# A change to a kernel

A Trainium2 kernel in raw Bass. Each change is traced through the code before it is run; then its result is given, and at the end why.

## The inputs

The reference program's inputs, by name, type and shape:

~~~text
x: float32 [16, 112, 256]
ctx_1024: float32 [16, 375, 256]
mask_Bx1xSxS2_ff1: float32 [16, 1, 112, 375]
g_xattn: float32 [2]
g_ffn: float32 [2]
L0_xattn_Wq: float32 [256, 1024]
L0_xattn_Wk: float32 [256, 1024]
L0_xattn_Wv: float32 [256, 1024]
L0_xattn_Wo: float32 [1024, 256]
L0_xattn_bo: float32 [256]
L0_ffn_w_gate: float32 [768, 256]
L0_ffn_w_up: float32 [768, 256]
L0_ffn_w_down: float32 [256, 768]
L1_xattn_wq_w: float32 [256, 256]
L1_xattn_wq_b: float32 [256]
L1_xattn_wk_w: float32 [256, 256]
L1_xattn_wk_b: float32 [256]
L1_xattn_wv_w: float32 [256, 256]
L1_xattn_wv_b: float32 [256]
L1_xattn_wo_w: float32 [256, 256]
L1_xattn_wo_b: float32 [256]
L1_ffn_norm_weight: float32 [256]
L1_ffn_router_w: float32 [8, 256]
L1_ffn_sw1: float32 [256, 1024]
L1_ffn_sb1: float32 [1024]
L1_ffn_sw2: float32 [1024, 256]
L1_ffn_sb2: float32 [256]
L1_ffn_ew1: float32 [8, 256, 1024]
L1_ffn_eb1: float32 [8, 1024]
L1_ffn_ew2: float32 [8, 1024, 256]
L1_ffn_eb2: float32 [8, 256]
~~~

## The kernel

This version passes the check below. Parts that the changes do not touch are left out, as marked.

~~~python
import concourse.bass as bass
from concourse import mybir
from contextlib import ExitStack
F32 = mybir.dt.float32
F16 = mybir.dt.float16
U32 = mybir.dt.uint32
I32 = mybir.dt.int32
ALU = mybir.AluOpType
ACT = mybir.ActivationFunctionType
AX = mybir.AxisListType
B, S, D, NC = 16, 112, 256, 375
T = B * S
KD = D // 128
NKV, KV = 3, 125
H = 16
DH0, DH1 = 64, 16
IN0 = H * DH0
CK0 = IN0 // 128
FF0 = 768
OC0 = FF0 // 128
FF1 = 1024
HC1 = FF1 // 128
# ... lines 23 to 28 stand in the diff
NCH = WN // CH
QBLK = 32
TG = 4
NG = B // TG
GW = TG * S
NP = H // 2
WS = 32.0
MAGIC = 12582912.0
QMAX = 32767.0
UQ = 65536.0
def wait(eng, sem, n):
    if not (isinstance(n, int) and n <= 0):
        eng.wait_ge(sem, n)
class Chain:
    def __init__(self, eng, sem):
        self.eng, self.sem, self.n = eng, sem, 0
    def __call__(self, instruction):
        self.n += 1
        instruction.then_inc(self.sem, 1)
        self.eng.wait_ge(self.sem, self.n)
def make_allocators(nc, ctx):
    def sb(name, shape, dt=F32):
        return ctx.enter_context(nc.sbuf_tensor(name, shape, dt))
    def ps(name, shape, dt=F32):
        return ctx.enter_context(nc.psum_tensor(name, shape, dt))
    def sem(name):
        return ctx.enter_context(nc.semaphore(name))
    return sb, ps, sem
# ... lines 57 to 62 left out
def setup_phase(nc, A, x_res, ident32, ident16, gates, x_in, g_in):
    with ExitStack() as ctx:
        sb, ps, sem = make_allocators(nc, ctx)
        zeroed, made = sem("id_zeroed"), sem("id_made")
        block = ctx.enter_context(nc.Block())
        @block.sync
        def _(sp):
            sp.dma_start(x_res[:], A["x"].rearrange("(t p) d -> p t d", p=S)).then_inc(x_in, 16)
# ... lines 71 to 73 left out
        def _(pool):
            for m in (ident32, ident16):
                nc.gpsimd.memset(m[:], 0.0).then_inc(zeroed, 1)
            pool.wait_ge(zeroed, 2)
            for m in (ident32, ident16):
                nc.gpsimd.affine_select(out=m[:], in_=m[:], compare_op=ALU.not_equal, fill=1.0, base=0,
                                        pattern=[[-1, 128]], channel_multiplier=1).then_inc(made, 1)
def norm_phase(nc, tag, x_res, ident32, xh, xl, n_out=None, rms_w=None, quant=None, weights=((), 0), start=None,
               quantiser=None):
    with ExitStack() as ctx:
        sb, ps, sem = make_allocators(nc, ctx)
# ... lines 85 to 95 left out
        SB = 3
        stage = sb(f"{tag}_stage", [128, SB, stage_cols]) if loads else None
        arrived = [sem(f"{tag}_w_in{i}") for i in range(SB)]
        scaled, w_hi, w_lo, rms_in, tanh_done = (sem(f"{tag}_{n}") for n in (
            "scaled", "w_hi", "w_lo", "rms_in", "tanh_done"))
        chain, var_ready, std_ready = sem(f"{tag}_chain"), sem(f"{tag}_var_ready"), sem(f"{tag}_std_ready")
        xn_ready, transposed, hi_done, lo_done = (sem(f"{tag}_{n}") for n in
                                                  ("xn_ready", "transposed", "hi_done", "lo_done"))
        amax_part, amax_all = sem(f"{tag}_amax_part"), sem(f"{tag}_amax_all")
        norms = 1 if rms_w is None else 2
        if quantiser is not None:
            quantiser.allocate(sb, ps, sem)
        block = ctx.enter_context(nc.Block())
        @block.sync
        def _(sp):
# ... lines 111 to 114 left out
            for i, (src, hi, lo) in enumerate(loads):
                wait(sp, w_lo, i - (SB - 1))
                sp.dma_start(stage[:, i % SB, 0:hi.free_size()].rearrange("p (a b) -> p a b", a=src.shape[1]),
                             src).then_inc(arrived[i % SB], 16)
        @block.vector
        def _(dve):
# ... lines 121 to 146 left out
            statistics(x_res, 1e-5, False)
            for t in range(B):
                last = nc.vector.tensor_scalar(xn[:, t, :], x_res[:, t, :], mv[:, t, 0:1], rstd[:, t:t + 1],
# ... lines 150 to 159 left out
            if quant is not None:
                link(last)
                nc.vector.tensor_reduce(amax[0:S, 0:1], xn[:], AX.XY, ALU.max,
# ... lines 163 to 169 left out
            for j in range(NG * KD):
                g, k = j // KD, j % KD
                dve.wait_ge(hi_done, j + 1)
                nc.vector.tensor_tensor(xl[:, k, g * GW:(g + 1) * GW], tp[:, j % 4, 0:GW],
                                        xh[:, k, g * GW:(g + 1) * GW], ALU.subtract).then_inc(lo_done, 1)
# ... lines 175 to 177 left out
        def _(pool):
            for i, (src, hi, lo) in enumerate(loads):
                pool.wait_ge(w_hi, i + 1)
                nc.gpsimd.tensor_tensor(lo, stage[:, i % SB, 0:hi.free_size()], hi, ALU.subtract).then_inc(w_lo, 1)
            if quant is not None:
                quantiser.divide(pool)
                pool.wait_ge(amax_part, 1)
                nc.gpsimd.partition_all_reduce(amax[:, 1:2], amax[:, 0:1], 128,
                                               bass.bass_isa.ReduceOp.max).then_inc(amax_all, 1)
                quantiser.multiply(pool)
        @block.scalar
        def _(act):
            def split(i):
                src, hi, lo = loads[i]
                st = stage[:, i % SB, 0:hi.free_size()]
                act.wait_ge(arrived[i % SB], 16 * (i // SB + 1))
# ... lines 194 to 206 left out
            if start is not None:
                _, g_in, gates, tanh_g = start
                act.wait_ge(g_in, 32)
                nc.scalar.activation(tanh_g[:], gates[:], ACT.Tanh).then_inc(tanh_done, 1)
            for j in range(NG * KD):
                g, k = j // KD, j % KD
                act.wait_ge(transposed, j + 1)
                nc.scalar.activation(xh[:, k, g * GW:(g + 1) * GW], tp[:, j % 4, 0:GW],
# ... lines 215 to 218 left out
        def _(pe):
            for j in range(NG * KD):
# ... lines 221 to 224 left out
                for i in range(TG):
                    last = nc.tensor.transpose(tp[:, j % 4, i * S:(i + 1) * S],
                                               xn[:, g * TG + i, k * 128:(k + 1) * 128], ident32[0:S, 0:S])
# ... lines 228 to 232 left out
def products(nc, out, pairs):
    n = len(pairs)
    for i, (wh, wl, mh, ml) in enumerate(pairs):
        nc.tensor.matmul(out, wh, mh, start=(i == 0), stop=False)
        nc.tensor.matmul(out, wh, ml, start=False, stop=False)
        last = nc.tensor.matmul(out, wl, mh, start=False, stop=(i == n - 1))
    return last
def attention0_phase(nc, A, x_res, xh, xl, ident32, tanh_g, ctx16, start):
    SC = float(DH0) ** -0.5 / (WS * WS)
    PW = 384
    with ExitStack() as ctx:
        sb, ps, sem = make_allocators(nc, ctx)
        wq, wk, wv = (sb(f"a0_{n}", [128, 2, KD, IN0], F16) for n in ("wq", "wk", "wv"))
        wo = sb("a0_wo", [128, 2, CK0, D], F16)
        norm_phase(nc, "n0", x_res, ident32, xh, xl, start=start, weights=([
# ... lines 248 to 275 left out
        (ctx_in, bo_in, zeroed, ctx_hi, ctx_lo, scored, max_ready, exp_done,
         p_transposed, pt_hi, pt_lo, pv_done, job_done, job_hi, job_lo,
         o_ready, chain, bo_scaled, bo_added, ctx_kept) = (sem(f"a0_{n}") for n in names)
# ... lines 279 to 313 left out
        def _(pe):
            def project(name, b, bank):
# ... lines 316 to 327 left out
                elif name[0] == "Q":
                    for i in range(4):
                        p = 4 * int(name[1]) + i
                        last = products(nc, ps_j[:, bank, i * S:(i + 1) * S], [
                            (wq[:, 0, k, p * 128:(p + 1) * 128], wq[:, 1, k, p * 128:(p + 1) * 128],
                             xh[:, k, b * S:(b + 1) * S], xl[:, k, b * S:(b + 1) * S]) for k in range(KD)])
                elif name[0] == "O":
                    for i in range(4):
                        k = 4 * int(name[2]) + i
                        last = nc.tensor.transpose(ps_j[:, bank, i * S:(i + 1) * S], on[:, k * 128:(k + 1) * 128],
                                                   ident32[0:S, 0:S])
# ... lines 339 to 366 left out
            def transposes(g):
                for i in range(2):
                    pe.wait_ge(exp_done, 2 * g + i + 1)
                    wait(pe, pt_lo, 2 * (g - 1) + i + 1)
                    for t in range(NKV):
                        mm = nc.tensor.transpose(ps_t[:, i, t * S:(t + 1) * S],
                                                 p32[:, g % 2, i, t * KV:t * KV + 128], ident32[0:S, 0:S])
# ... lines 374 to 453 left out
        def _(pool):
# ... lines 455 to 457 left out
            for b in range(B):
                nc.gpsimd.tensor_tensor(x_res[:, b, :], x_res[:, b, :], bo_g[:], ALU.add).then_inc(bo_added, 1)
# ... lines 460 to 470 left out
        def _(dve):
            link = Chain(dve, chain)
            def low(name, b):
                i = NUMBER[name, b]
                bank, c = i % 2, b % 2
                if name == "W":
                    dve.wait_ge(job_done, i + 1)
                    nc.vector.scalar_tensor_tensor(out=x_res[:, b, :], in0=ps_j[0:S, bank, 0:D], scalar=gate[:],
                                                   in1=x_res[:, b, :], op0=ALU.mult, op1=ALU.add).then_inc(job_lo, 1)
# ... lines 480 to 522 left out
            nc.vector.tensor_scalar(bo_g[:], bo[:], tanh_g[0:S, 0:1], None, ALU.mult).then_inc(bo_scaled, 1)
            link(nc.vector.tensor_scalar(gate[:], tanh_g[0:S, 0:1], 1.0 / (WS * WS), None, ALU.mult))
# ... lines 525 to 540 left out
def feed_forward0_phase(nc, A, x_res, xh, xl, ident32, tanh_g):
    with ExitStack() as ctx:
        sb, ps, sem = make_allocators(nc, ctx)
# ... lines 544 to 546 left out
        norm_phase(nc, "n1", x_res, ident32, xh, xl, quant=sx,
                   quantiser=WeightQuantiser(nc, A, wup, wgt, wdn, ident32))
        U, G = sb("f0_U", [128, OC0, T]), sb("f0_G", [128, OC0, T])
        sg_t = sb("f0_sig", [128, 2, T])
# ... lines 551 to 561 left out
        (job_done, copied, reduced, mx_part, mx_all, chain, scal, g_rounded, g_int, sig_done, u_rounded, t_done,
         g2_rounded, w_done, o_rounded, o_split, down_done, x_done,
         sig_raw, g2_int, o_hi) = (sem(f"f0_{n}") for n in names)
# ... lines 565 to 568 left out
        def _(pe):
            def group(g):
                for j in range(NJ):
                    w, o = (wup, wgt)[j // OC0], j % OC0
                    wait(pe, copied, g * NJ + (j - 5))
                    mm = products(nc, pj[:, j % 6, 0:GW], [
                        (w[:, 0, k, o * 128:(o + 1) * 128], w[:, 1, k, o * 128:(o + 1) * 128],
                         xh[:, k, bass.ds(g * GW, GW)], xl[:, k, bass.ds(g * GW, GW)]) for k in range(KD)])
# ... lines 577 to 599 left out
        def _(act):
            with act.Fori(0, NG) as g:
                for j in range(NJ):
                    dst, o = (U, G)[j // OC0], j % OC0
                    act.wait_ge(job_done, g * NJ + (j + 1))
                    nc.scalar.activation(dst[:, o, bass.ds(g * GW, GW)], pj[:, j % 6, 0:GW], ACT.Copy
# ... lines 606 to 630 left out
        def _(pool):
            for n in range(3):
# ... lines 633 to 635 left out
                nc.gpsimd.partition_all_reduce(am[:, c:c + k], mx[:, c:c + k], 128, bass.bass_isa.ReduceOp.max
# ... lines 637 to 642 left out
        def gated(dve, link, o):
# ... lines 644 to 648 left out
            link(nc.vector.tensor_reduce(omx[:, 0, o:o + 1], G[:, o, :], AX.X, ALU.max, apply_absolute_value=True))
        def add_down(dve, g):
            for t in range(g * TG, (g + 1) * TG):
                dve.wait_ge(down_done, t + 1)
                nc.vector.scalar_tensor_tensor(out=x_res[:, t, :], in0=po[0:S, t % 2, 0:D], scalar=gate[:],
                                               in1=x_res[:, t, :], op0=ALU.mult, op1=ALU.add).then_inc(x_done, 1)
        @block.vector
        def _(dve):
# ... lines 657 to 659 left out
            with dve.Fori(0, NG) as g:
                for i, src in enumerate((U, G)):
                    dve.wait_ge(copied, g * NJ + (i + 1) * OC0)
                    nc.vector.tensor_reduce(gmx[:, bass.ds(g, 1), i:i + 1].rearrange("p a b -> p (a b)"),
                                            src[:, :, bass.ds(g * GW, GW)], AX.XY, ALU.max,
                                            apply_absolute_value=True).then_inc(reduced, 1)
            dve.wait_ge(reduced, 2 * NG)
            nc.vector.tensor_reduce(mx[:, 0:2], gmx[:].rearrange("p g i -> p i g"), AX.X, ALU.max
# ... lines 668 to 684 left out
            nc.vector.tensor_reduce(mx[:, 2:3], omx[:, 0, :], AX.X, ALU.max).then_inc(mx_part, 1)
# ... lines 686 to 688 left out
            for o in range(OC0):
# ... lines 690 to 694 left out
                last = nc.vector.tensor_reduce(omx[:, 1, o:o + 1], G[:, o, :], AX.X, ALU.max,
                                               apply_absolute_value=True)
            link(last)
            nc.vector.tensor_reduce(mx[:, 3:4], omx[:, 1, :], AX.X, ALU.max).then_inc(mx_part, 1)
            dve.wait_ge(mx_all, 3)
            scale_of(am[:, 3:4], sc[:, 10:11], sc[:, 8:9], sc[:, 7:8])
            link(nc.vector.tensor_scalar(gate[:], sc[0:S, 8:9], tanh_g[0:S, 2:3], KU, ALU.mult, ALU.mult))
# ... lines 702 to 711 left out
class WeightQuantiser:
    NAMES = ("L0_ffn_w_up", "L0_ffn_w_gate", "L0_ffn_w_down")
    def __init__(self, nc, A, wup, wgt, wdn, ident32):
        self.nc, self.A, self.out, self.ident32 = nc, A, (wup, wgt, wdn), ident32
    def allocate(self, sb, ps, sem):
# ... lines 717 to 723 left out
        self.w_in = [sem(f"qw_w_in{m}") for m in range(3)]
        (self.chain, self.scales, self.divided, self.rounded, self.whole, self.ready, self.transposed, self.hi_done,
         self.lo_done) = (sem(f"qw_{n}") for n in ("chain", "scales", "divided", "rounded", "whole", "ready",
# ... lines 727 to 747 left out
    def block_scales(self, dve):
        link = Chain(dve, self.chain)
        link(self.nc.vector.memset(self.magic[:], MAGIC))
        for m in range(3):
            dve.wait_ge(self.w_in[m], 16)
            bmax, bscale, binv = (self.per_block(a, m) for a in (self.bmax, self.bscale, self.binv))
            link(self.nc.vector.tensor_reduce(bmax, self.blocks(self.w, m), AX.X, ALU.max,
# ... lines 755 to 778 left out
    def transpose(self, pe):
        for n, (m, k, c0, srcs) in enumerate(self.groups):
            pe.wait_ge(self.ready, m + 1)
            wait(pe, self.lo_done, n - 3)
            for i, s in enumerate(srcs):
                mm = self.nc.tensor.transpose(self.tp[:, n % 4, i * 128:(i + 1) * 128], self.q[:, s:s + 128],
                                              self.ident32[:])
# ... lines 786 to 799 left out
def attention1_phase(nc, A, x_res, xh, xl, ident32, ident16, tanh_g, ctx16):
    SC = float(DH1) ** -0.5 / (WS * WS)
# ... lines 802 to 806 left out
    with ExitStack() as ctx:
        sb, ps, sem = make_allocators(nc, ctx)
        wq, wk, wv, wo = (sb(f"a1_{n}", [128, 2, KD, D], F16) for n in ("wq", "wk", "wv", "wo"))
        norm_phase(nc, "n2", x_res, ident32, xh, xl, weights=([
# ... lines 811 to 841 left out
        (small_in, zeroed, own_made, scored, masked, max_ready, exp_done, p_transposed, pt_hi, hi_taken, pt_lo,
         pv_done, job_done, q_masked, job_hi, job_lo, o_ready, chain, bias_ready, bo_scaled,
         bo_added) = (sem(f"a1_{n}") for n in names)
        ctx_in = [sem(f"a1_ctx_in{i}") for i in range(2)]
        mask_in = [sem(f"a1_mask_in{i}") for i in range(2)]
# ... lines 847 to 880 left out
        def _(pe):
            def job(name, b):
# ... lines 883 to 901 left out
                elif name == "Q":
                    for h in range(KD):
                        last = products(nc, ps_j[:, h * S:(h + 1) * S], [
                            (wq[:, 0, k, h * 128:(h + 1) * 128], wq[:, 1, k, h * 128:(h + 1) * 128],
                             xh[:, k, b * S:(b + 1) * S], xl[:, k, b * S:(b + 1) * S]) for k in range(KD)])
                elif name == "OT":
                    for k in range(KD):
                        last = nc.tensor.transpose(ps_j[:, k * S:(k + 1) * S], on[:, k * 128:(k + 1) * 128],
                                                   ident32[0:S, 0:S])
# ... lines 911 to 927 left out
            def transposes(g):
                wait(pe, pt_lo, g - 1)
                for i in range(2):
                    pe.wait_ge(exp_done, 2 * g + i + 1)
                    for t in range(NKV):
                        mm = nc.tensor.matmul(ps_t[:, 2 * (g % 2) + i, t * S:(t + 1) * S],
                                              p32[:, g % 2, i, t * KV:t * KV + 128], ident32[0:S, 0:S],
# ... lines 935 to 1029 left out
        def _(pool):
# ... lines 1031 to 1041 left out
            for b in range(B):
                nc.gpsimd.tensor_tensor(x_res[:, b, :], x_res[:, b, :], bo_g[:], ALU.add).then_inc(bo_added, 1)
        @block.vector
        def _(dve):
# ... lines 1046 to 1049 left out
            def low(name, b):
                i, c = NUMBER[name, b], b % 2
                if name == "W":
                    dve.wait_ge(job_done, i + 1)
                    dve.wait_ge(bo_added, b + 1)
                    nc.vector.scalar_tensor_tensor(out=x_res[:, b, :], in0=ps_j[0:S, 0:D], scalar=gate[:],
                                                   in1=x_res[:, b, :], op0=ALU.mult, op1=ALU.add).then_inc(job_lo, 1)
# ... lines 1057 to 1105 left out
                nc.vector.tensor_scalar(bias_q[:, par, :], bias[:, 0, :], own[:, par:par + 1], None, ALU.mult
                                        ).then_inc(bias_ready, 1)
            nc.vector.tensor_scalar(bo_g[:], bo[:], tanh_g[0:S, 1:2], None, ALU.mult).then_inc(bo_scaled, 1)
            link(nc.vector.tensor_scalar(gate[:], tanh_g[0:S, 1:2], 1.0 / (WS * WS), None, ALU.mult))
            dve.wait_ge(zeroed, CONSTS)
            for name, b in FIRST:
                low(name, b)
            for g in range(SLOTS):
                if g < G:
                    maxima(g)
                for name, b in slot_job(g):
                    low(name, b)
                if 0 <= g - 2 < G and (g - 2) % NP == NP - 1:
                    normalise((g - 2) // NP)
def load_chunk(sp, A, stage, arrived, e, q):
    c, dst = q * CH, stage[:, q % LB, :]
    if c < W1N:
        k, c = c // FF1, c % FF1
        src = A["w1"][bass.ds(e, 1), k * 128:(k + 1) * 128, c:c + CH].rearrange("e p n -> p (e n)")
    else:
        r = (c - W1N) // D * 128
# ... lines 1127 to 1133 stand in the diff
        b2_32 = sb("r_b2", [E + 1, D])
        zeros = sb("r_zeros", [128, ROW])
        ex, prob = sb("r_ex", [S, B, E]), sb("r_prob", [S, B, E])
        top = sb("r_top", [S, B, 8])
        idx = sb("r_idx", [S, B, 8], U32)
        idxf = sb("r_idxf", [S, B, 2])
        num_e, num_t = sb("r_num_e", [128, E]), sb("r_num_t", [128, MAXT])
        den, rden = sb("r_den", [S, B]), sb("r_rden", [S, B])
        hot = sb("r_hot", [S, 2, B, E])
        both = sb("r_both", [S, B, E], F16)
        share = sb("r_share", [S, 2, B])
        wts, tmp = sb("r_wts", [S, B, E]), sb("r_tmp", [S, B, E])
        before = sb("r_before", [S, 128], F16)
        ones = sb("r_ones", [S, 128], F16)
        sums = sb("r_sums", [128, 2, B, E])
        count = sb("r_count", [128, B, E])
        tiles = sb("r_tiles", [128, E])
        ends = sb("r_ends", [128, 2, E])
        base = sb("r_base", [128, E])
        slot = sb("r_slot", [S, B, E])
# ... lines 1154 to 1159 stand in the diff
        names = ("b2_in", "logits", "exp_done", "chain", "consts", "both_ready", "ranked", "wts_ready",
                 "ones_set", "transposed", "wT_hi", "b2_hi", "z_set", "cleared", "numbered")
        (b2_in, logits, exp_done, chain, consts, both_ready, ranked, wts_ready, ones_set, transposed,
         wT_hi, b2_hi, z_set, cleared, numbered) = (sem(f"r_{n}") for n in names)
        block = ctx.enter_context(nc.Block())
        @block.sync
        def _(sp):
            sp.dma_start(b2_32[:], A["b2"]).then_inc(b2_in, 16)
            for q in range(LB):
                load_chunk(sp, A, stage, arrived, E, q)
# ... lines 1170 to 1177 stand in the diff
            nc.gpsimd.memset(ones[:], 1.0)
            pool.wait_ge(ones_set, 1)
            nc.gpsimd.affine_select(out=before[:], in_=before[:], compare_op=ALU.is_gt, fill=0.0, base=0,
                                    pattern=[[1, 128]], channel_multiplier=-1)
            nc.gpsimd.iota(num_e[:], pattern=[[1, E]], base=0, channel_multiplier=0,
                           allow_small_or_imprecise_dtypes=True)
            nc.gpsimd.iota(num_t[:], pattern=[[1, MAXT]], base=0, channel_multiplier=0,
                           allow_small_or_imprecise_dtypes=True)
            nc.gpsimd.memset(wT[:, 1], 0.0)
            nc.gpsimd.memset(wT[:, 0], 1.0).then_inc(consts, 1)
            nc.gpsimd.memset(zeros[:], 0.0).then_inc(z_set, 1)
            nc.gpsimd.iota(norm[:, :, D], pattern=[[S, B]], base=-T, channel_multiplier=1,
                           allow_small_or_imprecise_dtypes=True).then_inc(numbered, 1)
            pool.wait_ge(numbered, 1)
        @block.tensor
        def _(pe):
            for t in range(B):
                tt = slice(t * S, (t + 1) * S)
                mm = products(nc, pr[0:S, t * E:(t + 1) * E], [
                    (xh[:, k, tt], xl[:, k, tt], rw[:, 0, k, :], rw[:, 1, k, :]) for k in range(KD)])
            mm.then_inc(logits, 1)
            pe.wait_ge(consts, 1)
            pe.wait_ge(both_ready, 1)
            for i, m in enumerate((before, ones)):
                mm = nc.tensor.matmul(pc[:, i, 0:B * E], m[:], both[:].rearrange("p t e -> p (t e)"),
                                      start=True, stop=True)
            mm.then_inc(ranked, 1)
            pe.wait_ge(wts_ready, 1)
            for t in range(B):
                mm = nc.tensor.transpose(pT[0:E, t // 4, (t % 4) * S:(t % 4 + 1) * S], wts[:, t, :],
                                         ident32[0:S, 0:S])
            mm.then_inc(transposed, 1)
        @block.scalar
        def _(act):
            act.wait_ge(logits, 1)
            nc.scalar.activation(ex[:], pr[0:S, 0:B * E].rearrange("p (t e) -> p t e", t=B), ACT.Exp,
                                 scale=-1.0 / WS).then_inc(exp_done, 1)
            act.wait_ge(b2_in, 16)
            nc.scalar.activation(b2[:, 0], b2_32[:], ACT.Copy, scale=WS).then_inc(b2_hi, 1)
            act.wait_ge(consts, 1)
            act.wait_ge(transposed, 1)
            nc.scalar.activation(wT[0:E, 0].rearrange("p (g t) s -> p g (t s)", g=4), pT[0:E, :, 0:4 * S],
                                 ACT.Copy).then_inc(wT_hi, 1)
# ... lines 1221 to 1226 stand in the diff
            for t in range(B):
                last = nc.vector.max(top[:, t, :], prob[:, t, :])
            link(last)
            for t in range(B):
                last = nc.vector.max_index(idx[:, t, :], top[:, t, :], prob[:, t, :])
            link(last)
            link(nc.vector.tensor_copy(idxf[:], idx[:, :, 0:2]))
            dve.wait_ge(consts, 1)
            for i in range(2):
                link(nc.vector.tensor_tensor(hot[:, i], num_e[0:S].unsqueeze(1).to_broadcast([S, B, E]),
                                             idxf[:, :, i:i + 1].to_broadcast([S, B, E]), ALU.is_equal))
            nc.vector.tensor_tensor(both[:], hot[:, 0], hot[:, 1], ALU.add).then_inc(both_ready, 1)
            link(nc.vector.tensor_tensor(den[:], top[:, :, 0], top[:, :, 1], ALU.add))
            link(nc.vector.tensor_scalar(den[:], den[:], 1e-6, None, ALU.add))
            link(nc.vector.reciprocal(rden[:], den[:]))
            for i in range(2):
                link(nc.vector.tensor_tensor(share[:, i], top[:, :, i], rden[:], ALU.mult))
                link(nc.vector.tensor_tensor((wts, tmp)[i][:], hot[:, i],
                                             share[:, i].unsqueeze(2).to_broadcast([S, B, E]), ALU.mult))
            link(nc.vector.tensor_tensor(wts[:], wts[:], tmp[:], ALU.add))
            nc.vector.tensor_scalar(norm[:, :, D + 1:ROW], wts[:], tanh_g[0:S, 3:4], 1.0 / WS, ALU.mult, ALU.mult
# ... lines 1248 to 1251 left out
            for step in (1, 2, 4, 8):
                dst = sums[:, turn]
                nc.vector.tensor_copy(dst[:, 0:step], src[:, 0:step])
                link(nc.vector.tensor_tensor(dst[:, step:], src[:, step:], src[:, 0:B - step], ALU.add))
                src, turn = dst, 1 - turn
            link(nc.vector.tensor_scalar(tiles[:], src[:, B - 1], 63.5, 1.0 / 128.0, ALU.add, ALU.mult))
            link(nc.vector.tensor_scalar(tiles[:], tiles[:], MAGIC, None, ALU.add))
            link(nc.vector.tensor_scalar(tiles[:], tiles[:], -MAGIC, None, ALU.add))
            run, turn = tiles[:], 0
            for step in (1, 2, 4):
                dst = ends[:, turn]
                nc.vector.tensor_copy(dst[:, 0:step], run[:, 0:step])
                link(nc.vector.tensor_tensor(dst[:, step:], run[:, step:], run[:, 0:E - step], ALU.add))
                run, turn = dst, 1 - turn
            link(nc.vector.tensor_tensor(base[:], run, tiles[:], ALU.subtract))
            link(nc.vector.tensor_scalar(base[:], base[:], 128.0, None, ALU.mult))
            link(nc.vector.tensor_tensor(slot[:], src[0:S], count[0:S], ALU.subtract))
            link(nc.vector.tensor_tensor(slot[:], pc[0:S, 0, 0:B * E].rearrange("p (t e) -> p t e", t=B), slot[:],
                                         ALU.add))
            link(nc.vector.tensor_tensor(slot[:], slot[:], base[0:S].unsqueeze(1).to_broadcast([S, B, E]), ALU.add))
            for i in range(2):
                link(nc.vector.tensor_tensor(tmp[:], hot[:, i], slot[:], ALU.mult))
                link(nc.vector.tensor_reduce(pos[:, i], tmp[:], AX.X, ALU.add))
            nc.vector.tensor_copy(slot_idx[:], pos[:])
# ... lines 1276 to 1282 stand in the diff
            nc.vector.scalar_tensor_tensor(out=b2[:, 1], in0=b2_32[:], scalar=WS, in1=b2[:, 0], op0=ALU.mult,
                                           op1=ALU.subtract)
            dve.wait_ge(wT_hi, 1)
            nc.vector.tensor_tensor(wT[0:E, 1].rearrange("p (g t) s -> p g (t s)", g=4), pT[0:E, :, 0:4 * S],
                                    wT[0:E, 0].rearrange("p (g t) s -> p g (t s)", g=4), ALU.subtract)
def shared_expert_phase(nc, A, x_res, xh, xl, norm, wh, wl, wT, b2, slot_idx, tile_hot, tile_b1, xg, stage, arrived,
                        tanh_g):
    LAG, RING = 3, 4
    PER = NCH // 4
    with ExitStack() as ctx:
        sb, ps, sem = make_allocators(nc, ctx)
        b1 = sb("s_b1", [128, E + 1, HC1])
        bsel = sb("s_bsel", [128, MAXT, E])
        gate = sb("s_gate", [S, 1])
        h32 = sb("s_h32", [128, 2, GW])
        hh, hl = sb("s_hh", [128, RING, GW], F16), sb("s_hl", [128, RING, GW], F16)
        p1 = ps("s_p1", [128, 4, 512])
        p2 = ps("s_p2", [128, TG, 512])
        names = ("b1_in", "w_hi", "w_lo", "up_done", "relu_done", "h_hi", "h_lo", "down_done", "bias_chain",
                 "added", "gate_made", "scattered")
        (b1_in, w_hi, w_lo, up_done, relu_done, h_hi, h_lo, down_done, bias_chain, added, gate_made,
         scattered) = (sem(f"s_{n}") for n in names)
        block = ctx.enter_context(nc.Block())
        def place(w, e, q):
            return w[:].rearrange("p e n -> p (e n)")[:, bass.ds(e * WN + q * CH, CH)]
        @block.sync
        def _(sp):
            sp.dma_start(b1[:], A["b1T"]).then_inc(b1_in, 16)
            for q in range(LB, NCH):
                wait(sp, w_lo, q - (LB - 1))
                load_chunk(sp, A, stage, arrived, E, q)
            with sp.Fori(0, E) as e:
                for q in range(NCH):
                    sp.wait_ge(w_lo, e * NCH + (NCH + q - (LB - 1)))
                    load_chunk(sp, A, stage, arrived, e, q)
        @block.gpsimd
        def _(pool):
            for t in range(B):
                for i in range(2):
                    nc.gpsimd.indirect_dma_start(xg, bass.IndirectOffsetOnAxis(slot_idx[:, i, t:t + 1], 0),
                                                 norm[:, t, :], None).then_inc(scattered, 16)
            pool.wait_ge(scattered, 2 * B * 16)
        @block.scalar
        def _(act):
            def split(e, slot, q):
                act.wait_ge(arrived[q % LB], (e + 1) * (16 * NCH // LB) + 16 * (q // LB + 1))
                nc.scalar.activation(place(wh, slot, q), stage[:, q % LB, :], ACT.Copy, scale=WS).then_inc(w_hi, 1)
# ... lines 1330 to 1353 left out
        def _(dve):
            def split(e, slot, q):
                dve.wait_ge(w_hi, e * NCH + (NCH + q + 1))
                nc.vector.scalar_tensor_tensor(out=place(wl, slot, q), in0=stage[:, q % LB, :], scalar=WS,
                                               in1=place(wh, slot, q), op0=ALU.mult, op1=ALU.subtract
                                               ).then_inc(w_lo, 1)
            nc.vector.tensor_scalar(gate[:], tanh_g[0:S, 3:4], 1.0 / WS, None, ALU.mult).then_inc(gate_made, 1)
# ... lines 1361 to 1364 left out
            def choose_bias(j):
                link(nc.vector.tensor_tensor(bsel[:], tile_hot[:],
                                             b1[:, 0:E, j].unsqueeze(1).to_broadcast([128, MAXT, E]), ALU.mult))
                link(nc.vector.tensor_reduce(tile_b1[:, :, j], bsel[:], AX.X, ALU.add))
            def add(g):
                dve.wait_ge(down_done, g * HC1 + HC1)
                for i in range(TG):
                    xt = x_res[:, bass.ds(g * TG + i, 1), :].rearrange("p a d -> p (a d)")
                    nc.vector.scalar_tensor_tensor(out=xt, in0=p2[0:S, i, 0:D], scalar=gate[:], in1=xt,
                                                   op0=ALU.mult, op1=ALU.add).then_inc(added, 1)
            def group(g, weights, first=False):
                for j in range(HC1):
# ... lines 1377 to 1379 left out
                    if j == LAG - 1 and not first:
# ... lines 1381 to 1384 left out
                    if first:
                        choose_bias(j)
            dve.wait_ge(b1_in, 16)
            group(0, 2, first=True)
# ... lines 1389 to 1395 left out
        def _(pe):
            w1h, w1l = (w[:, E - 1, 0:W1N].rearrange("p (k n) -> p k n", k=KD) for w in (wh, wl))
            w2h, w2l = (w[:, E - 1, W1N:].rearrange("p (k n) -> p k n", k=HC1) for w in (wh, wl))
            pe.wait_ge(w_lo, W1N // CH)
            def second(g, j):
                if j == 0:
                    wait(pe, added, g * TG)
                    for i in range(TG):
                        wt = [wT[:, part, bass.ds(g * TG + i, 1), :].rearrange("p a s -> p (a s)") for part in (0, 1)]
                        for part, (a, b) in enumerate(((0, 0), (0, 1), (1, 0))):
                            nc.tensor.matmul(p2[0:S, i, 0:D], wt[a], b2[:, b], start=(part == 0), stop=False)
                pe.wait_ge(h_lo, g * HC1 + (j + 1))
                for i in range(TG):
                    ii, r = slice(i * S, (i + 1) * S), j % RING
                    for part, (a, b) in enumerate(((hh, w2h), (hh, w2l), (hl, w2h))):
                        mm = nc.tensor.matmul(p2[0:S, i, 0:D], a[:, r, ii], b[:, j, :], start=False,
                                              stop=(j == HC1 - 1 and part == 2))
                mm.then_inc(down_done, 1)
            def group(g, first=False):
                for j in range(HC1):
                    wait(pe, relu_done, g * HC1 + (j - 3))
                    jj = slice(j * 128, (j + 1) * 128)
                    products(nc, p1[:, j % 4, 0:GW], [
                        (w1h[:, k, jj], w1l[:, k, jj], xh[:, k, bass.ds(g * GW, GW)], xl[:, k, bass.ds(g * GW, GW)])
                        for k in range(KD)]).then_inc(up_done, 1)
                    if j == LAG and first:
                        pe.wait_ge(w_lo, NCH)
                    if j >= LAG:
                        second(g, j - LAG)
                    elif not first:
                        second(g - 1, j + HC1 - LAG)
            group(0, first=True)
            with pe.Fori(1, NG) as g:
# ... lines 1429 to 1435 stand in the diff
        sb, ps, sem = make_allocators(nc, ctx)
        xt32 = sb("e_xt32", [128, XR, ROW])
        xth, xtl = sb("e_xth", [128, 2, D], F16), sb("e_xtl", [128, 2, D], F16)
        h32 = sb("e_h32", [128, 4, 512])
        hh, hl = sb("e_hh", [128, HR, FF1], F16), sb("e_hl", [128, HR, FF1], F16)
        y = sb("e_y", [128, YR, D])
        lane = sb("e_lane", [128, 1])
        spare, picked = sb("e_spare", [128, 2, 1]), sb("e_picked", [128, 2, E])
        share, target = sb("e_share", [128, MAXT, 1]), sb("e_target", [128, MAXT, 1], U32)
        px = ps("e_px", [128, 2, 512])
# ... lines 1446 to 1454 stand in the diff
        def _(sp):
            for i in range(MAXT):
                wait(sp, x_transposed, i - XR + 1)
# ... lines 1458 to 1473 stand in the diff
                for k in range(KD):
                    mm = nc.tensor.transpose(px[:, i % 2, k * 128:(k + 1) * 128],
                                             xt32[:, i % XR, k * 128:(k + 1) * 128], ident32[:])
                mm.then_inc(x_transposed, 1)
            def up(i, j):
                if j == 0:
                    pe.wait_ge(x_lo, i + 1)
                if j % 4 == 0:
                    wait(pe, relu_done, HC1 * (i - 2) + j + 4)
                at = [first[i] + (k * FF1 + j * 128) for k in range(KD)]
                mm = products(nc, p1[:, 2 * (i % 2) + j // 4, (j % 4) * 128:(j % 4 + 1) * 128], [
                    (wfh[:, bass.ds(at[k], 128)], wfl[:, bass.ds(at[k], 128)],
                     xth[:, i % 2, k * 128:(k + 1) * 128], xtl[:, i % 2, k * 128:(k + 1) * 128])
                    for k in range(KD)])
                if j % 4 == 3:
                    mm.then_inc(up_done, 1)
            def down(i, j):
                if j == 0:
                    wait(pe, y_ready, i - 1)
                if j % 4 == 0:
                    pe.wait_ge(h_lo, 2 * i + j // 4 + 1)
                at = first[i] + (W1N + j * D)
                jj, r = slice(j * 128, (j + 1) * 128), i % HR
                h, l = wfh[:, bass.ds(at, D)], wfl[:, bass.ds(at, D)]
# ... lines 1498 to 1504 left out
            for i in range(MAXT + LAG):
                if i + 1 < MAXT:
                    expert(i + 1)
                for j in range(HC1):
                    if i < MAXT:
# ... lines 1510 to 1512 left out
                    if j == HC1 // 2 - 1 and i + 1 < MAXT:
                        transpose(i + 1)
        @block.scalar
        def _(act):
# ... lines 1517 to 1520 left out
            def relu(i, j):
# ... lines 1522 to 1525 left out
                nc.scalar.activation(h32[:, 2 * (i % 2) + c, (j % 4) * 128:(j % 4 + 1) * 128],
                                     p1[:, 2 * (i % 2) + c, (j % 4) * 128:(j % 4 + 1) * 128], ACT.Relu,
                                     bias=tile_b1[:, i, j:j + 1], scale=1.0 / WS).then_inc(relu_done, 1)
# ... lines 1529 to 1534 left out
            for i in range(MAXT):
                for j in range(HC1):
# ... lines 1537 to 1539 left out
                    if j == 3 and i + 1 < MAXT:
# ... lines 1541 to 1543 left out
            high(MAXT - 1, 1)
        @block.vector
        def _(dve):
# ... lines 1547 to 1550 left out
            def read_row(i):
                row, r = xt32[:, i % XR, :], i % 2
                dve.wait_ge(xt_in[i % XR], 16 * (i // XR + 1))
                wait(dve, row_read, i - 1)
                nc.vector.tensor_scalar(spare[:, r, :], row[:, D:D + 1], 0.0, lane[:], ALU.is_equal, ALU.mult)
                nc.vector.tensor_tensor(picked[:, r, :], row[:, D + 1:ROW], tile_hot[:, i, :], ALU.mult
                                        ).then_inc(row_parts, 1)
                dve.wait_ge(row_parts, i + 1)
                nc.vector.scalar_tensor_tensor(out=target[:, i, :], in0=spare[:, r, :], scalar=float(T),
                                               in1=row[:, D:D + 1], op0=ALU.add, op1=ALU.add)
                nc.vector.tensor_reduce(share[:, i, :], picked[:, r, :], AX.X, ALU.add).then_inc(row_read, 1)
# ... lines 1562 to 1566 left out
            def result(i):
                dve.wait_ge(down_done, i + 1)
                dve.wait_ge(row_read, i + 1)
                wait(dve, y_out, 16 * (i - YR + 1))
                nc.vector.tensor_scalar(y[:, i % YR, :], p2[:, i % 2, 0:D], share[:, i, :], None, ALU.mult
                                        ).then_inc(y_ready, 1)
            dve.wait_ge(laned, 1)
            split_x(0)
            read_row(0)
            for i in range(MAXT + LAG + 1):
                if i > LAG:
                    result(i - LAG - 1)
                if 1 <= i <= MAXT:
                    low(i - 1, 1)
                if i + 1 < MAXT:
                    split_x(i + 1)
                if i < MAXT:
                    low(i, 0)
                if i + 1 < MAXT:
                    read_row(i + 1)
        @block.gpsimd
        def _(pool):
            nc.gpsimd.iota(lane[:], pattern=[[0, 1]], base=0, channel_multiplier=1,
                           allow_small_or_imprecise_dtypes=True).then_inc(laned, 1)
            pool.wait_ge(based, 16)
# ... lines 1592 to 1605 stand in the diff
        with ExitStack() as c2:
            norm = c2.enter_context(nc.sbuf_tensor("norm", [S, B, ROW], F32))
            stage = c2.enter_context(nc.sbuf_tensor("w_stage", [128, LB, CH], F32))
            arrived = [c2.enter_context(nc.semaphore(f"w_in{i}")) for i in range(LB)]
            with ExitStack() as c3:
                rms_w = c3.enter_context(nc.sbuf_tensor("rms_w", [S, D], F32))
# ... lines 1612 to 1622 stand in the diff
        x_res = sb("x_res", [S, B, D])
        ident32, ident16 = sb("ident32", [128, 128]), sb("ident16", [128, 128], F16)
# ... lines 1625 to 1631 stand in the diff
        attention0_phase(nc, A, x_res, xh, xl, ident32, tanh_g, ctx16, (x_in, g_in, gates, tanh_g))
# ... lines 1633 to 1639 stand in the diff
        "x": g["x"].reshape(T, D),
        "ctxT": g["ctx_1024"].reshape(B * NC, D).T.reshape(KD, 128, B * NC),
        "g_xattn": g["g_xattn"],
        "g_ffn": g["g_ffn"],
    }
    a["mask"] = g["mask_Bx1xSxS2_ff1"].reshape(B, S, NC)
    a["L1_qkv_bT"] = np.stack([g[f"L1_xattn_{n}_b"] for n in ("wq", "wk", "wv")]).reshape(3, KD, 128).transpose(2, 0, 1)
    a["w1"] = np.concatenate([g["L1_ffn_ew1"], g["L1_ffn_sw1"][None]])
    a["w2"] = np.concatenate([g["L1_ffn_ew2"], g["L1_ffn_sw2"][None]])
    a["b1T"] = np.concatenate([g["L1_ffn_eb1"], g["L1_ffn_sb1"][None]]).reshape(E + 1, HC1, 128).transpose(2, 0, 1)
    a["b2"] = np.concatenate([g["L1_ffn_eb2"], g["L1_ffn_sb2"][None]])
    a["router_wT"] = g["L1_ffn_router_w"].T.reshape(KD, 128, E).transpose(1, 0, 2)
    for n in ("L0_xattn_Wq", "L0_xattn_Wk", "L0_xattn_Wv", "L0_xattn_Wo", "L0_xattn_bo", "L0_ffn_w_gate",
              "L0_ffn_w_up", "L0_ffn_w_down", "L1_xattn_wq_w", "L1_xattn_wk_w", "L1_xattn_wv_w", "L1_xattn_wo_w",
              "L1_xattn_wo_b", "L1_ffn_norm_weight"):
        a[n] = g[n]
    return {k: np.ascontiguousarray(v) for k, v in a.items()}
def kernel(**inputs):
    import numpy as _np
    import concourse.bacc as _bacc
    from concourse import mybir as _mybir
# ... lines 1661 to 1664 left out
    args = {n: nc.dram_tensor(f"in_{n}", a.shape, _mybir.dt.from_np(a.dtype), kind="ExternalInput").ap()
            for n, a in laid.items()}
    out = nc.dram_tensor("out_x", (B, S, D), F32, kind="ExternalOutput").ap()
# ... lines 1668 to 1670 left out
~~~

## The check

Each version is built for the chip and then run in the instruction-level simulator with its race detector on. The run must end, and the outputs must be finite and agree with the reference within bounds. A version can fail by a data race, a semaphore race, a deadlock, NaN or inf, wrong values, a read of memory that it has not written, or a refusal by the build. The simulator fills memory that was never written with NaN and refuses most reads of bytes that still belong to an earlier tile.

## Change 1, to the kernel above

~~~diff
--- before.py
+++ after.py
@@ -23,6 +23,8 @@
 E = 8
 MAXT = (2 * T + E * 127) // 128
 ROW = D + 1 + E
+PACK = 7
+NPACK = (MAXT + PACK - 1) // PACK
 W1N, W2N = KD * FF1, HC1 * D
 WN = W1N + W2N
 CH, LB = 512, 4
@@ -1127,7 +1129,7 @@
         src = A["w2"][bass.ds(e, 1), r:r + (CH // D) * 128, :].rearrange("e (k p) n -> p (e k) n", p=128)
         dst = dst.rearrange("p (k n) -> p k n", n=D)
     sp.dma_start(dst, src).then_inc(arrived[q % LB], 16)
-def router_phase(nc, A, xh, xl, rw, norm, slot_idx, tile_expert, tile_hot, wT, b2, xg, acc, stage, arrived,
+def router_phase(nc, A, xh, xl, rw, norm, slot_idx, tile_expert, tile_hot, wT, b2, xg, stage, arrived,
                  ident32, tanh_g):
     with ExitStack() as ctx:
         sb, ps, sem = make_allocators(nc, ctx)
@@ -1154,6 +1156,7 @@
         pos = sb("r_pos", [S, 2, B])
         reach = sb("r_reach", [128, MAXT, E - 1])
         tile_ex = sb("r_tile_ex", [128, MAXT])
+        digit, packed = sb("r_digit", [1, MAXT]), sb("r_packed", [1, NPACK])
         pr = ps("r_pr", [128, 512])
         pc = ps("r_pc", [128, 2, 512])
         pT = ps("r_pT", [128, 4, 512])
@@ -1170,8 +1173,7 @@
             sp.wait_ge(z_set, 1)
             sp.dma_start(xg.rearrange("(p r) d -> p r d", p=128),
                          zeros[:].unsqueeze(1).to_broadcast([128, MAXT, ROW])).then_inc(cleared, 16)
-            sp.dma_start(acc[T:T + 128, :], zeros[:, 0:D]).then_inc(cleared, 16)
-            sp.wait_ge(cleared, 32)
+            sp.wait_ge(cleared, 16)
         @block.gpsimd
         def _(pool):
             nc.gpsimd.memset(before[:], 1.0).then_inc(ones_set, 1)
@@ -1221,6 +1223,9 @@
         @block.vector
         def _(dve):
             link = Chain(dve, chain)
+            for i in range(PACK):
+                last = nc.vector.memset(digit[:, i:MAXT:PACK], float(8 ** i))
+            link(last)
             dve.wait_ge(exp_done, 1)
             link(nc.vector.tensor_scalar(ex[:], ex[:], 1.0, None, ALU.add))
             link(nc.vector.reciprocal(prob[:], ex[:]))
@@ -1276,7 +1281,9 @@
             link(nc.vector.tensor_tensor(reach[:], num_t[:].unsqueeze(2).to_broadcast([128, MAXT, E - 1]),
                                          run[:, 0:E - 1].unsqueeze(1).to_broadcast([128, MAXT, E - 1]), ALU.is_ge))
             link(nc.vector.tensor_reduce(tile_ex[:], reach[:], AX.X, ALU.add))
-            nc.vector.tensor_copy(tile_expert[:], tile_ex[0:1, :])
+            link(nc.vector.tensor_tensor(digit[:], digit[:], tile_ex[0:1, :], ALU.mult))
+            link(nc.vector.tensor_reduce(packed[:], digit[:].rearrange("p (a b) -> p a b", b=PACK), AX.X, ALU.add))
+            nc.vector.tensor_copy(tile_expert[:], packed[:])
             nc.vector.tensor_tensor(tile_hot[:], num_e[:].unsqueeze(1).to_broadcast([128, MAXT, E]),
                                     tile_ex[:].unsqueeze(2).to_broadcast([128, MAXT, E]), ALU.is_equal)
             dve.wait_ge(b2_hi, 1)
@@ -1429,7 +1436,7 @@
                 group(g)
             for j in range(HC1 - LAG, HC1):
                 second(NG - 1, j)
-def routed_experts_phase(nc, x_res, wh, wl, tile_expert, tile_hot, tile_b1, xg, acc, out, ident32):
+def routed_experts_phase(nc, x_res, wh, wl, tile_expert, tile_hot, tile_b1, xg, out, ident32):
     XR, HR, YR = 3, 3, 3
     LAG = 2
     with ExitStack() as ctx:
@@ -1446,9 +1453,9 @@
         p1 = ps("e_p1", [128, 4, 512])
         p2 = ps("e_p2", [128, 2, 512])
         names = ("x_transposed", "x_hi", "x_lo", "up_done", "relu_done", "h_hi", "h_lo", "down_done",
-                 "y_ready", "y_out", "based", "laned", "row_parts", "row_read", "stored")
+                 "y_ready", "y_out", "based", "laned", "row_parts", "row_read")
         (x_transposed, x_hi, x_lo, up_done, relu_done, h_hi, h_lo, down_done, y_ready, y_out, based, laned,
-         row_parts, row_read, stored) = (sem(f"e_{n}") for n in names)
+         row_parts, row_read) = (sem(f"e_{n}") for n in names)
         xt_in = [sem(f"e_xt_in{i}") for i in range(XR)]
         block = ctx.enter_context(nc.Block())
         @block.sync
@@ -1458,16 +1465,16 @@
                 wait(sp, row_read, i - XR + 1)
                 sp.dma_start(xt32[:, i % XR, :], xg[i * 128:(i + 1) * 128, :]).then_inc(xt_in[i % XR], 16)
                 if i == XR - 1:
-                    sp.dma_start(acc[0:T, :].rearrange("(t p) d -> p t d", p=S), x_res[:]).then_inc(based, 16)
+                    sp.dma_start(out.rearrange("t p d -> p t d"), x_res[:]).then_inc(based, 16)
             sp.wait_ge(y_out, 16 * MAXT)
-            sp.dma_start(out.rearrange("t p d -> (t p) d"), acc[0:T, :]).then_inc(stored, 16)
-            sp.wait_ge(stored, 16)
         @block.tensor
         def _(pe):
             wfh, wfl = (w[:].rearrange("p e n -> p (e n)") for w in (wh, wl))
             first = {}
+            experts = [pe.snap(pe.value_load(tile_expert[0:1, n:n + 1], min_val=0, max_val=8 ** PACK - 1))
+                       for n in range(NPACK)]
             def expert(i):
-                first[i] = pe.snap(pe.value_load(tile_expert[0:1, i:i + 1], min_val=0, max_val=E - 1) * WN)
+                first[i] = pe.snap(experts[i // PACK] // 8 ** (i % PACK) % 8 * WN)
             def transpose(i):
                 pe.wait_ge(xt_in[i % XR], 16 * (i // XR + 1))
                 wait(pe, x_lo, i - 1)
@@ -1592,14 +1599,15 @@
             for i in range(MAXT):
                 pool.wait_ge(y_ready, i + 1)
                 wait(pool, y_out, 16 * i)
-                nc.gpsimd.indirect_dma_start(acc, bass.IndirectOffsetOnAxis(target[:, i, :], 0),
-                                             y[:, i % YR, :], None, compute_op=ALU.add).then_inc(y_out, 16)
-def moe_phase(nc, A, x_res, xh, xl, ident32, tanh_g, xg, acc, out):
+                nc.gpsimd.indirect_dma_start(out.rearrange("t p d -> (t p) d"),
+                                             bass.IndirectOffsetOnAxis(target[:, i, :], 0), y[:, i % YR, :], None,
+                                             bounds_check=T - 1, oob_is_err=False, compute_op=ALU.add).then_inc(y_out, 16)
+def moe_phase(nc, A, x_res, xh, xl, ident32, tanh_g, xg, out):
     with ExitStack() as ctx:
         sb, ps, sem = make_allocators(nc, ctx)
         tile_hot = sb("tile_hot", [128, MAXT, E])
         slot_idx = sb("slot_idx", [S, 2, B], U32)
-        tile_expert = sb("tile_expert", [1, MAXT], I32)
+        tile_expert = sb("tile_expert", [1, NPACK], I32)
         tile_b1 = sb("tile_b1", [128, MAXT, HC1])
         wT, b2 = sb("wT", [E + 1, 2, B, S], F16), sb("b2", [E + 1, 2, D], F16)
         wh, wl = sb("wh", [128, E, WN], F16), sb("wl", [128, E, WN], F16)
@@ -1612,11 +1620,11 @@
                 rw = c3.enter_context(nc.sbuf_tensor("router_w", [128, 2, KD, E], F16))
                 norm_phase(nc, "n3", x_res, ident32, xh, xl, n_out=norm[:, :, 0:D], rms_w=(A["L1_ffn_norm_weight"], rms_w),
                            weights=([(A["router_wT"], flat(rw[:, 0]), flat(rw[:, 1]))], KD * E))
-                router_phase(nc, A, xh, xl, rw, norm, slot_idx, tile_expert, tile_hot, wT, b2, xg, acc, stage,
+                router_phase(nc, A, xh, xl, rw, norm, slot_idx, tile_expert, tile_hot, wT, b2, xg, stage,
                              arrived, ident32, tanh_g)
             shared_expert_phase(nc, A, x_res, xh, xl, norm, wh, wl, wT, b2, slot_idx, tile_hot, tile_b1, xg, stage,
                                 arrived, tanh_g)
-        routed_experts_phase(nc, x_res, wh, wl, tile_expert, tile_hot, tile_b1, xg, acc, out, ident32)
+        routed_experts_phase(nc, x_res, wh, wl, tile_expert, tile_hot, tile_b1, xg, out, ident32)
 def program(nc, A, out):
     with ExitStack() as ctx:
         sb, ps, sem = make_allocators(nc, ctx)
@@ -1625,7 +1633,6 @@
         gates, tanh_g = sb("gates", [128, 4]), sb("tanh_g", [128, 4])
         xh, xl = sb("xh", [128, KD, T], F16), sb("xl", [128, KD, T], F16)
         xg = nc.dram_tensor("slots_in", (MAXT * 128, ROW), F32, kind="Internal").ap()
-        acc = nc.dram_tensor("sums", (T + 128, D), F32, kind="Internal").ap()
         ctx16 = nc.dram_tensor("ctx16", (B, 128, 2 * KD * NC), F16, kind="Internal").ap()
         x_in, g_in = sem("x_in"), sem("g_in")
         setup_phase(nc, A, x_res, ident32, ident16, gates, x_in, g_in)
@@ -1633,7 +1640,7 @@
         feed_forward0_phase(nc, A, x_res, xh, xl, ident32, tanh_g)
         attention1_phase(nc, A, x_res, xh, xl, ident32, ident16, tanh_g, ctx16)
         clear_semaphores(nc)
-        moe_phase(nc, A, x_res, xh, xl, ident32, tanh_g, xg, acc, out)
+        moe_phase(nc, A, x_res, xh, xl, ident32, tanh_g, xg, out)
 def lay_out(inputs, np):
     g = {k: np.ascontiguousarray(v) for k, v in inputs.items()}
     a = {
~~~

### Trace

1. The diff, hunk by hunk.
- Constants: `PACK = 7`, `NPACK`. T = 1792, MAXT = (3584 + 1016) // 128 = 35, NPACK = 41 // 7 = 5.
- `router_phase` loses `acc` and gains `digit` [1, 35] and `packed` [1, 5], fp32 SBUF.
- Router sync: the clearing of `acc[T:T + 128]` goes; `cleared` is waited at 16.
- Router vector, start: seven strided memsets into `digit`, one `link(last)`.
- Router vector, end: `digit` times `tile_ex[0:1, :]`, reduce into `packed`, copy into `tile_expert`.
- `routed_experts_phase`: `acc` and `stored` go; `x_res` is stored straight into `out`, incrementing `based`; the final copy goes.
- Tensor engine: five `value_load`s at the start; `first[i]` by divide and modulo.
- GpSimd: the accumulating scatter targets `out` with `bounds_check=T - 1, oob_is_err=False`.
- `moe_phase`, `program`: `tile_expert` becomes [1, 5] int32; `acc` is dropped from calls.

2. Do the memsets cover `digit`? `digit[:, i:MAXT:PACK]` for i = 0 names columns 0, 7, 14, 21, 28; for i = 3, columns 3, 10, 17, 24, 31; for i = 6, columns 6, 13, 20, 27, 34. Seven sets of five give all 35 columns, each once, and column c holds 8^(c % 7). No two memsets share an element. Only the last carries the `chain` increment. The Trainium skill, page "PSUM — Partial Sum Buffer", calls the VectorE queue strict FIFO and says engine-attached updates fire on completion. The first reader of `digit` comes dozens of `link` waits later on the same engine. `Chain` counts its own `n`, so the added link shifts all later counts consistently.

3. Are the packing instructions ordered? `link(...tensor_reduce(tile_ex...))` precedes the multiply, so `tile_ex` is complete. The multiply is linked, then the reduce into `packed` is linked, then `tensor_copy(tile_expert[:], packed[:])` reads it. Both SBUF inputs of the multiply start at partition 0, the same quadrant. The `tile_hot` instruction after the copy reads `tile_ex` and `num_e`, which the new lines do not write. The rearrange `(a b)` with b = 7 gives [1, 5, 7], since 35 = 5 · 7 exactly, and the X reduce gives [1, 5], the shape of `packed`.

4. Is the packed number exact? `tile_ex` sums `reach` over E − 1 = 7 entries of 0 or 1, so it lies in 0..7. The largest word is 7 · (8^7 − 1) / 7 = 2,097,151, below 2^24, so every product and partial sum is exact in fp32 and the conversion to int32 loses nothing. It equals `max_val=8 ** PACK - 1`, so the declared range holds.

5. Does decoding return the tile's expert? Python evaluates `experts[i // PACK] // 8 ** (i % PACK) % 8 * WN` as ((x // 8^k) % 8) · WN. Tile 0: word 0, k = 0, x % 8. Tile 17: word 2, k = 3; column 17 = 2 · 7 + 3 carries weight 8^3. Tile 34: word 4, k = 6, x // 262144 % 8. With experts 0,0,0,0,1,1,1 in tiles 0..6, the word is 4096 + 32768 + 262144 = 299,008; tile 4 gives 299008 // 4096 = 73, 73 % 8 = 1. The offset is at most 7 · 4096 = 28,672, and `down` adds at most 2048 + 7 · 256 + 256 = 4096, ending at 32,768 = E · WN, inside `wh`. `tile_expert` is written in the router block and read two blocks later, by the same engines as before. How the builder lowers `//` and `%` on a snapped value, and how many registers five live words cost, the Trainium skill does not say; the verdict does not rest on it.

6. The removed clearing. It took one increment of `cleared` with it. One DMA remains, adding 16, and `sp.wait_ge(cleared, 16)` is met only by its full completion. `zeros` is still read after `sp.wait_ge(z_set, 1)`.

7. The base store. `out.rearrange("t p d -> p t d")` is [112, 16, 256], matching `x_res` [S, B, D]; flat row t · 112 + p receives `x_res[p, t]`, the same mapping as `(t p) d -> p t d` on `acc`. The token number in `norm[:, :, D]` is p + 112 t − T, and `read_row` adds T back, giving that same row. Can a scatter reach `out` before the base lands? `pool.wait_ge(based, 16)` stands before the scatter loop, and `based` has one producer. All 1792 rows are written before the first accumulate reads them.

8. The scatters against each other. Trip 0 waits `y_ready` ≥ 1; `wait(pool, y_out, 0)` is skipped. Trip 17 waits `y_out` ≥ 272, trip 34 waits ≥ 544. One scatter is in flight at a time, which is what the Trainium skill, page "DMA: Bandwidth & Descriptors", asks for accumulating DMAs on the same bytes. The same page requires unique destination indices in one DMA: a tile holds one expert's tokens, each once, and empty lanes get distinct numbers (step 9). The accumulate is issued from GpSimd, the queue that page names for it.

9. The empty lanes. An unfilled row of `xg` is zero, so `is_equal` gives 1, `spare` = lane and `target` = T + lane, 1792..1919. A filled row has a column D value in −1792..−1, never zero, so `spare` = 0 and `target` lies in 0..1791. Formerly the empty lanes landed in the 128 spare rows of `acc`. `out` has 1792 rows, so these indices now exceed it. Is this an access out of bounds? `bounds_check=T - 1` admits 1791 as the last index, and `oob_is_err=False` asks that larger ones are not an error. The limit separates exactly the two ranges. For a tile wholly past the last expert's end, all 128 indices exceed it. Whether such a DMA still adds 16 to `y_out`: the DMA page says that on the software path all 16 engines post their increment whatever the transfer shape; it does not treat skipped indices by name. Empty lanes carry `share` = 0, so their `y` rows are finite zeros.

10. The removed final copy. It took `stored` and its wait. `sp.wait_ge(y_out, 16 * MAXT)` remains, 560, reached after all 35 scatters complete, and these follow `based`. So the block ends with every write to `out` landed. The `names` tuple has 14 entries and the unpacking 14 targets. `result` still waits `y_out` ≥ 16 (i − 2) before reusing a `y` slot. New SBUF use is 160 bytes per partition against 120 freed in `tile_expert`.

11. Weighing. No printed line shows an unordered access, an ambiguous wait, an uncovered read or a wrong index. The riskiest new access is the accumulating scatter into `out` with indices 1792..1919, closed by `bounds_check=T - 1, oob_is_err=False`, and ordered behind the base store by `pool.wait_ge(based, 16)`. Next comes the divide and modulo on the tensor engine's sequencer values, where a build refusal remains possible but is not shown by the code. The version is expected to pass.

Verdict before the run: it passes the check (chance of passing: 77 in 100).

### Result

The version passed the check.

## Why change 1 passed

A near version failed with a data race:

~~~text
RaceCondition: Single-core race (core 0)
READ(r_digit) without proper synchronization with prior op WRITE(r_digit) which is DVE instruction #2520, but this READ is only synchronized with DVE instructions through #2519.
Prior Instruction I-23893 : DVE Memset wait:S[r_chain]>=37 out=[dt.float32@r_digit_set:[[35, 1], [7, 5]]] mode=Const constant=1065353216 
Current Instruction I-23900 : DVE TensorTensor out=[dt.float32@r_digit_set:[[35, 1], [1, 35]]] in=[dt.float32@r_digit_set:[[35, 1], [1, 35]], dt.float32@r_tile_ex_set:[[35, 1], [1, 35]]] op=AluOpType.mult  update:S[r_chain]++1
~~~

From that version to this one:

~~~diff
--- before.py
+++ after.py
@@ -1224,4 +1224,7 @@
         def _(dve):
             link = Chain(dve, chain)
+            for i in range(PACK):
+                last = nc.vector.memset(digit[:, i:MAXT:PACK], float(8 ** i))
+            link(last)
             dve.wait_ge(exp_done, 1)
             link(nc.vector.tensor_scalar(ex[:], ex[:], 1.0, None, ALU.add))
@@ -1279,6 +1282,4 @@
                                          run[:, 0:E - 1].unsqueeze(1).to_broadcast([128, MAXT, E - 1]), ALU.is_ge))
             link(nc.vector.tensor_reduce(tile_ex[:], reach[:], AX.X, ALU.add))
-            for i in range(PACK):
-                nc.vector.memset(digit[:, i:MAXT:PACK], float(8 ** i))
             link(nc.vector.tensor_tensor(digit[:], digit[:], tile_ex[0:1, :], ALU.mult))
             link(nc.vector.tensor_reduce(packed[:], digit[:].rearrange("p (a b) -> p a b", b=PACK), AX.X, ALU.add))
~~~

The weakest place was the fill of `digit`: seven memsets write it on VectorE, and `tensor_tensor(digit[:], digit[:], tile_ex[0:1, :], ALU.mult)` reads it on the same engine. The deciding rule is in the Trainium skill, page "VectorE: DVE Perf Modes": the pipeline drain does not make a same-engine read-after-write safe, and a semaphore removes the hazard. The message applies that rule.

In the near version the memsets stood directly before the multiply, with no increment on them and no wait between them and the multiply. The message names I-23893, a memset with pattern `[7, 5]` and constant 1065353216, the bits of 1.0, so the i = 0 fill. The reader, I-23900, comes seven instructions later and is synchronized only through #2519, while the write is #2520.

This version moves the memsets to the start of the vector block and adds `link(last)`: the seventh memset increments `chain` on completion and the engine waits for it, long before the multiply.

The skill page also measured that one intervening DVE op removes the stale read, so the check, in naming a pair with six memsets between, is stricter than that measurement; on a chip the exposed write would likely be the i = 6 memset (not run). The skipped scatter indices 1792..1919 passed in the simulator only; their handling on a chip is not run.

The trace in hindsight. Step 2 decided it: `link(last)` and the later `link` waits order the memsets before the multiply. Step 11 ranked the scatter as riskiest and did not name this read. The result settles, for the build and simulator, the `//` and `%` on snapped values (step 5) and the skipping of out-of-range indices with `y_out` still counted (step 9). Both steps rested on behaviour that the code does not print.

To carry over. When a change in raw Bass adds a VectorE memset or other fill that a later VectorE instruction reads, check that a completion increment and a wait on it, or an explicit drain, lie between them; program order on the engine does not order the read after the write.
